# A change to a kernel

A Trainium2 kernel in raw Bass for eight cores. Each change is traced through the code before it is run; then its result is given, and at the end why.

## The inputs

The reference program's inputs, by name, type and shape, before any split over the cores:

~~~text
x: float32 [2, 256, 512]
ctx_2048: float32 [2, 4096, 512]
mask_1xSxS2_ff0: float32 [1, 256, 4096]
L0_xattn_Wq: float32 [512, 2048]
L0_xattn_bq: float32 [2048]
L0_xattn_Wk: float32 [512, 512]
L0_xattn_bk: float32 [512]
L0_xattn_Wv: float32 [512, 512]
L0_xattn_bv: float32 [512]
L0_xattn_Wo: float32 [2048, 512]
L0_xattn_qn_w: float32 [128]
L0_xattn_kn_w: float32 [128]
L0_attn_wq: float32 [512, 512]
L0_attn_wk: float32 [512, 512]
L0_attn_wv: float32 [512, 512]
L0_attn_wo: float32 [512, 512]
L0_attn_lambda_q1: float32 [16]
L0_attn_lambda_k1: float32 [16]
L0_attn_lambda_q2: float32 [16]
L0_attn_lambda_k2: float32 [16]
L0_attn_subln_w: float32 [32]
L0_ffn_w_gate_up: float32 [4096, 512]
L0_ffn_w_proj: float32 [512, 2048]
~~~

## The kernel

This version passes the check below. Parts that the changes do not touch are left out, as marked.

~~~python
from contextlib import ExitStack
import concourse.bass as bass
from concourse import mybir
F32 = mybir.dt.float32
F32R = mybir.dt.float32r
BF16 = mybir.dt.bfloat16
ALU = mybir.AluOpType
ACT = mybir.ActivationFunctionType
AX = mybir.AxisListType
P = 128
BANK = 512
B, S, D = 2, 256, 512
SE = 4096
NH, NKV, HD = 16, 4, 128
GROUP = NH // NKV
DC = D // P
QT = S // P
CORES = 8
SHARE = CORES // B
ROWS = S // SHARE
LN_EPS = 1e-5
PARTS = 4
ER = SE // PARTS
ET = ER // P
ECH = ER // BANK
UNITS = NKV * QT
USC = ECH * GROUP
SCORES = UNITS * USC
STEPS = UNITS * ET
LEAD = USC + GROUP + 2
HUGE = 3.0e38
DH, DE = 16, 32
DHEADS = D // DE
HC = P // DE
LAMBDA_INIT = 0.8 - 0.6 * 2.718281828459045 ** (-0.3 * 12)
H = 4 * D
QG = 64
NG = D // QG
GU_PIECES = 2 * H // P
PIECES = GU_PIECES + DC * (H // BANK)
FT = H // P
FFN_EPS = 2.0 ** -23
class Memory:
    def __init__(self, nc, ctx, tag):
        self.nc, self.ctx, self.tag = nc, ctx, tag
        self.sems = []
        ctx.callback(self.clear)
    def clear(self):
        if self.sems:
            self.nc.clear_and_free_semaphores(self.sems)
            self.nc.all_engine_barrier()
    def sb(self, name, shape, dt=F32):
        return self.ctx.enter_context(self.nc.sbuf_tensor(f"{self.tag}_{name}", shape, dt))
    def ps(self, name, shape=(P, BANK), dt=F32):
        return self.ctx.enter_context(self.nc.psum_tensor(f"{self.tag}_{name}", list(shape), dt))
    def sem(self, name):
        self.sems.append(self.nc.alloc_semaphore(f"{self.tag}_{name}"))
        return self.sems[-1]
def f32(ap):
    return ap.bitcast(F32)
def cross_order():
    order = []
    ternary_lag = {"Qa": 2, "Qb": 6, "Qc": 7, "Qd": 8, "Qe": 11, "Qf": 13}
    def ternary(step):
        for what, lag in ternary_lag.items():
            i, early = divmod(step - lag, 4)
            if early == 0 and 0 <= i < PIECES:
                order.append((what, 0, i))
    early = {47: "C0", 48: "C1", 49: "C2", 50: "K0", 52: "K1", 54: "X0 K2", 56: "V0 C3 X1", 57: "K3", 58: "V1 C4 X2",
             60: "V2 C5 X3", 61: "K4"}
    first = ("C0 M0 C1 L0 K0 D0 M1 K1 V0 w0 X0 C2 V1 w1 C3 G0 K2 G1 C4 X1 w2 G2 Y0 K3 G3 Y1 w3 X2 G4 Y2 G5 Y3 "
             "G6 Y4 V2 G7 Y5 C5 K4 Y6 V3 Y7 X3 I0")
    output_weights = [6, 7, 10, 11, 14, 15, 18, 19, 24, 25, 28, 29, 40, 41, 44, 45]
    late = ("C6 K5 X4 S0 V4 C7 K6 X5 S1 V5 K7 X6 S2 V6 S3 X7 V7 S4 E0 S5 E1 S6 E2 S7 E3 S8 S9 S10 S11 T0 H0 A0 "
            "S12 T1 H1 B0 S13")
    def add(part, text):
        for word in text.split():
            order.append((word[0], part, int(word[1:])))
    exponentials = (0, 1, 3, 4)
    for part in range(PARTS):
        last = part == PARTS - 1
# ... lines 82 to 123 left out
def cross_attention_stage(nc, ident, ident16, neghalf, headeps, ones, p, mask_sb, o, tw, ins, q_dram, ternary_dram,
                          dw, dw_in, diff_inputs):
    d_kT, d_v, d_qm, fold, subs = diff_inputs
    x_dram, context, mask, Wq, bq, Wkv, bk, bv, Wo, ffn_w = (
        ins[n] for n in ("x", "context", "mask", "Wq", "bq", "Wkv", "bk", "bv", "Wo", "ffn_w"))
    order = cross_order()
    with ExitStack() as ctx:
# ... lines 131 to 157 left out
        def take(*shape):
            n = shape[0] * (shape[1] if len(shape) > 1 else 1)
            taken[0] += n
            a = tw[:, taken[0] - n:taken[0]]
            return a if len(shape) == 1 else a.rearrange("p (a b) -> p a b", b=shape[1])
        lam, prod, dots, lexp, ldiff, factor, sub, half1, half, fold1, d_stats, d_mv, d_veps, d_rstd = (
            take(*shape) for shape in ((4, DH), (2, DH), (2,), (2,), (1,), (1,), (1,), (2 * HC,), (2 * HC,), (ROWS,),
                                       (QT, 6), (QT, 2), (QT,), (QT,)))
# ... lines 166 to 181 left out
        rs = m.sb("rs", [P, NKV])
        max_old = m.sb("max_old", [P, UNITS, GROUP])
        max_mid = m.sb("max_mid", [P, UNITS, GROUP])
        max_new = m.sb("max_new", [P, UNITS, GROUP])
        total = m.sb("total", [P, UNITS, GROUP])
        rtotal = m.sb("rtotal", [P, UNITS, GROUP])
        beta = m.sb("beta", [P, UNITS, GROUP])
        part_sum = m.sb("part_sum", [P, 2, GROUP])
        diff = m.sb("diff", [P, 2, GROUP])
        alpha = m.sb("alpha", [P, 2, GROUP])
        tw16 = m.sb("tw16", [P, 3, BANK], BF16)
        tsign = m.sb("tsign", [P, BANK], BF16)
        tabs = m.sb("tabs", [P, NG])
        tscale = m.sb("tscale", [P, 2, NG], BF16)
        tlimit = m.sb("tlimit", [P, NG])
        tbig = m.sb("tbig", [P, BANK], BF16)
        that = m.sb("that", [P, BANK], BF16)
        tr = m.sb("tr", [P, BANK], BF16)
        trT = m.sb("trT", [P, 2, BANK], BF16)
        ps_s = [m.ps(f"ps_s{i}") for i in range(2)]
        ps_pT = [m.ps(f"ps_pT{i}") for i in range(2)]
        ps_oT = m.ps("ps_oT")
        ps_k = m.ps("ps_k")
        ps_v = m.ps("ps_v")
        ps_turn = m.ps("ps_turn")
        d_ps_q = (ps_s[1], ps_oT)
        d_ps_k = (ps_pT[0], ps_s[1])
        d_ps_v = (ps_pT[1], ps_turn)
        ps_y = (ps_k, ps_v)
        w_in = [[m.sem(f"w_in{i}_{c}") for c in range(DC)] for i in range(2)]
        wo_in = m.sem("wo_in")
# ... lines 213 to 293 left out
        d_xn_done = m.sem("d_xn_done")
        d_xT_ps = m.sem("d_xT_ps")
        d_xT_done = m.sem("d_xT_done")
        d_q_ps = m.sem("d_q_ps")
        d_qm_done = m.sem("d_qm_done")
        d_k_ps = m.sem("d_k_ps")
        d_v_ps = m.sem("d_v_ps")
        dve_waited = m.sem("dve_waited")
        tw_in = m.sem("tw_in")
        tw16_done = m.sem("tw16_done")
        tsign_done = m.sem("tsign_done")
        tabsolute_done = m.sem("tabsolute_done")
        tabs_done = m.sem("tabs_done")
        tscale_done = m.sem("tscale_done")
        tlimit_done = m.sem("tlimit_done")
        tbig_done = m.sem("tbig_done")
        tmag_done = m.sem("tmag_done")
        that_done = m.sem("that_done")
        tdelta_done = m.sem("tdelta_done")
        tr_done = m.sem("tr_done")
        trT_ps = m.sem("trT_ps")
        trT_done = m.sem("trT_done")
        t_stored = [m.sem(f"t_stored{i}") for i in range(2)]
        block = ctx.enter_context(nc.Block())
        def heads(a):
            return a.rearrange("p (h d) -> p h d", d=HD)
        def over_heads(a):
            return a.unsqueeze(2).to_broadcast([P, GROUP, HD])
        def grouped(a):
            return a.rearrange("p (g k) -> p g k", k=QG)
        def over_group(a):
            return a.unsqueeze(2).to_broadcast([P, NG, QG])
        @block.sync
        def _(sp):
            def load_context(tile):
                if tile < PARTS * ET:
                    if tile >= 2:
                        sp.wait_ge(cT_lo_done, tile - 1)
                    sp.dma_start(c_in[:, tile % 2, :], context[tile].rearrange("p c n -> p (c n)"))\
                      .then_inc(ctx_in[tile % 2], 16)
            def load_queries(n):
                if n < PARTS * UNITS:
                    sp.wait_ge(s_ps, (n - 1) * USC)
                    if n < 4:
                        sp.wait_ge(q_stored[n % 2], UNITS // 2 * 16)
                    sp.dma_start(f32(q[:, n % 2]), q_dram[n % UNITS].rearrange("a p n -> p a n"))\
                      .then_inc(q_in[n % 2], 16)
            def load_mask(part):
                if part >= 1:
                    sp.wait_ge(scored, part * SCORES)
                else:
                    sp.wait_ge(qb_done, UNITS)
                for t in range(QT):
                    sp.dma_start(mask_sb[:, t, :], mask[t * P:(t + 1) * P, part * ER:(part + 1) * ER])\
                      .then_inc(mask_in, 16)
            def load_ternary(k):
                if k < PIECES:
                    if k >= 1:
                        sp.wait_ge(tw16_done, k)
                    sp.dma_start(tw[:, :], ffn_w[k]).then_inc(tw_in, 16)
            def load_output_weights(pair):
                sp.wait_ge(cT_lo_done, PARTS * ET)
                sp.wait_ge(w_lo_done, 2 * DC + 2 * pair)
                sp.dma_start(wo_raw[:, :, :], Wo[pair]).then_inc(wo_in, 16)
# ... lines 358 to 375 left out
            for what, part, i in order:
# ... lines 377 to 387 left out
                elif what == "S" and i % USC == USC - 1:
# ... lines 389 to 391 left out
                    if i == SCORES - 1 and part == PARTS - 1:
                        sp.wait_ge(scored, PARTS * SCORES)
                        sp.dma_start(dw[0], ins["dweights"][0]).then_inc(dw_in[0], 16)
                        sp.wait_ge(tr_done, PIECES)
                        for k in range(4):
                            sp.dma_start(lam[:, k, :], ins["lambdas"][k].partition_broadcast(P))\
                              .then_inc(d_small_in, 16)
                        sp.dma_start(sub, ins["subln_w"]).then_inc(d_small_in, 16)
                elif what == "X" and part * ET + i == PARTS * ET - 1:
                    load_output_weights(0)
                elif what == "Qa":
                    load_ternary(i + 1)
                elif what == "Qf":
                    sp.wait_ge(trT_done, i + 1)
                    sp.dma_start(ternary_dram[i], trT[:, i % 2, :]).then_inc(t_stored[i % 2], 16)
                elif what == "P" and i % 2 == 1 and i + 1 < NH:
                    load_output_weights((i + 1) // 2)
                elif what == "O" and i == 2 * QT - 1:
                    sp.wait_ge(oF_ps, 2 * QT)
                    for t in range(QT):
                        sp.dma_start(o[:, QT + t, :], x_dram[t]).then_inc(x_again, 16)
                elif what == "T" and part == PARTS - 1 and i == STEPS - ET - 1:
                    sp.wait_ge(pT_ps, PARTS * STEPS - ET)
                    for k in (1, 2):
                        sp.dma_start(dw[k], ins["dweights"][k]).then_inc(dw_in[k], 16)
            for i in range(2):
                sp.wait_ge(t_stored[i], PIECES // 2 * 16)
        @block.tensor
        def _(pe):
            turn_free = []
            v_free = []
            def wait_free(free, sem, count):
                for waited in free:
                    pe.wait_ge(*waited)
                free[:] = [(sem, count)]
            def project(tile, ps, slot, done):
                pe.wait_ge(cT_lo_done, tile + 1)
                n = 0
                for c in range(DC):
                    if tile == 0:
                        pe.wait_ge(w_lo_done, slot * DC + c + 1)
                    for a, w in ((cT_hi, w_hi), (cT_hi, w_lo), (cT_lo, w_hi)):
                        last = nc.tensor.matmul(ps[:, :], a[:, tile % 3, c, :], w[slot][:, c, :],
                                                start=(n == 0), stop=(n == 3 * DC - 1))
                        n += 1
                last.then_inc(done, 1)
            for what, part, i in order:
# ... lines 439 to 475 left out
                elif what == "V":
                    wait_free(v_free, v_lo_done, part * ET + i + 1)
                    project(part * ET + i, ps_v, 1, v_ps)
                elif what == "X":
# ... lines 480 to 503 left out
                elif what == "T":
# ... lines 505 to 511 left out
                    for r in range(GROUP):
                        last = nc.tensor.transpose(ps_pT[n % 2][:, r * P:(r + 1) * P],
                                                   p[:, u % 2, r, e * P:(e + 1) * P], ident[:, :])
                    last.then_inc(pT_ps, 1)
                elif what == "W":
# ... lines 517 to 523 left out
                    for k, (v, w) in enumerate(((v_hi, pT_hi), (v_lo, pT_hi), (v_hi, pT_lo))):
                        last = nc.tensor.matmul(ps_oT[:, :], v[:, e, g * HD:(g + 1) * HD], w[:, n % 2, :],
                                                start=(e == 0 and k == 0), stop=(e == ET - 1 and k == 2))
                    last.then_inc(pv_done, 1)
                elif what == "J":
                    unit = part * UNITS + i
                    pe.wait_ge(oT_done, unit + 1)
                    wait_free(turn_free, oN_done, unit + 1)
                    for r in range(GROUP):
                        last = nc.tensor.transpose(ps_turn[:, r * P:(r + 1) * P], oT[:, r * P:(r + 1) * P],
                                                   ident[:, :])
                    last.then_inc(oN_ps, 1)
                elif what == "Qf":
                    pe.wait_ge(tr_done, i + 1)
                    wait_free(v_free, trT_done, i + 1)
                    for c in range(DC):
                        last = nc.tensor.transpose(ps_v[:, :].bitcast(BF16)[:, c * P:(c + 1) * P],
                                                   tr[:, c * P:(c + 1) * P], ident16[:, :])
                    last.then_inc(trT_ps, 1)
                elif what == "O":
                    pe.wait_ge(joined, part * UNITS + i + 1)
                    wait_free(turn_free, oF_lo_done, i + 1)
                    for r in range(GROUP):
                        last = nc.tensor.transpose(ps_turn[:, r * P:(r + 1) * P], o[:, i, r * HD:(r + 1) * HD],
                                                   ident[:, :])
                    last.then_inc(oF_ps, 1)
                elif what == "Z":
                    g, t = i // QT, i % QT
                    pe.wait_ge(oF_lo_done, i + 1)
                    pe.wait_ge(w_lo_done, 2 * DC + (g + 1) * GROUP)
                    if i < QT:
                        pe.wait_ge(ssq_done, PARTS * ET)
                        for waited in v_free:
                            pe.wait_ge(*waited)
                    for r in range(GROUP):
                        for k, (a, w) in enumerate(((oF_hi, w_hi), (oF_hi, w_lo), (oF_lo, w_hi))):
                            last = nc.tensor.matmul(ps_y[t][:, :], a[:, r * P:(r + 1) * P], w[g % 2][:, r, :],
                                                    start=(g == 0 and r == 0 and k == 0),
                                                    stop=(g == NKV - 1 and r == GROUP - 1 and k == 2))
# ... lines 563 to 606 left out
        def _(act):
            def split(slot):
                for c in range(DC):
                    act.wait_ge(w_in[slot][c], 16)
                    nc.scalar.copy(w_hi[slot][:, c, :], w_raw[slot][:, c, :]).then_inc(w_hi_done, 1)
            for what, part, i in order:
                if what == "M":
                    split(i)
                elif what == "D":
                    for t in range(QT):
                        act.wait_ge(xT_ps, t + 1)
                        nc.scalar.copy(pT_hi[:, t, :], ps_pT[t][:, :]).then_inc(xT_hi_done, 1)
                elif what == "w":
                    act.wait_ge(wq_in[(i + 1) % NKV], 16)
                    if i >= 2:
                        act.wait_ge(q_ps, (i - 1) * QT)
                    for c in range(DC):
                        nc.scalar.copy(wq_hi[i % 2][:, c, :], wq_raw[(i + 1) % NKV][:, c, :]).then_inc(wq_hi_done, 1)
                elif what == "G":
                    act.wait_ge(qb_done, i + 1)
# ... lines 627 to 650 left out
                elif what == "V":
                    tile = part * ET + i
                    act.wait_ge(v_ps, tile + 1)
                    if part >= 1:
                        act.wait_ge(pv_done, part * STEPS - ET + i + 1)
                    nc.scalar.copy(v_hi[:, i, :], ps_v[:, :]).then_inc(v_hi_done, 1)
                elif what == "X":
                    tile = part * ET + i
# ... lines 659 to 672 left out
                elif what == "B":
# ... lines 674 to 677 left out
                    nc.scalar.activation(alpha[:, unit % 2, :], diff[:, unit % 2, :], ACT.Exp).then_inc(alpha_done, 1)
                    nc.scalar.copy(max_old[:, i, :], max_new[:, i, :]).then_inc(max_kept, 1)
                elif what == "H":
                    n = part * STEPS + i
                    act.wait_ge(pT_ps, n + 1)
                    if n >= 2:
                        act.wait_ge(pv_done, n - 1)
                    nc.scalar.copy(pT_hi[:, n % 2, :], ps_pT[n % 2][:, :]).then_inc(pT_hi_done, 1)
                elif what == "U":
                    unit = part * UNITS + i
                    act.wait_ge(pv_done, (unit + 1) * ET)
                    if unit >= 1:
                        act.wait_ge(oN_ps, unit)
                    nc.scalar.copy(oT[:, :], ps_oT[:, :]).then_inc(oT_done, 1)
                elif what == "J" and part < PARTS - 1:
                    unit = part * UNITS + i
                    act.wait_ge(oN_ps, unit + 1)
                    if unit >= 1:
                        act.wait_ge(joined, unit)
                    nc.scalar.copy(oN[:, :], ps_turn[:, :]).then_inc(oN_done, 1)
                elif what == "Qb":
                    act.wait_ge(tw16_done, i + 1)
                    if i >= 1:
                        act.wait_ge(that_done, i)
                    nc.scalar.activation(tbig[:, :], tw16[:, i % 3, :], ACT.Abs).then_inc(tabsolute_done, 1)
                    nc.scalar.activation(tsign[:, :], tw16[:, i % 3, :], ACT.Sign).then_inc(tsign_done, 1)
                elif what == "Qf":
                    act.wait_ge(trT_ps, i + 1)
                    if i >= 2:
                        act.wait_ge(t_stored[i % 2], i // 2 * 16)
                    nc.scalar.copy(trT[:, i % 2, :], ps_v[:, :].bitcast(BF16)[:, 0:BANK]).then_inc(trT_done, 1)
                elif what == "P":
                    g, r = i // GROUP, i % GROUP
                    if g >= 2:
                        act.wait_ge(y_ps, (g - 1) * QT)
                    else:
                        act.wait_ge(v_ps, PARTS * ET)
                    act.wait_ge(wo_in, (i // 2 + 1) * 16)
                    nc.scalar.copy(w_hi[g % 2][:, r, :], wo_raw[:, i % 2, :]).then_inc(w_hi_done, 1)
                elif what == "O":
                    act.wait_ge(oF_ps, i + 1)
                    if i >= 1:
                        act.wait_ge(y_ps, i)
# ... lines 721 to 727 left out
                elif what == "h":
                    act.wait_ge(d_xT_ps, i + 1)
                    nc.scalar.copy(d_xT[:, :, i * P:(i + 1) * P], ps_s[0][:, :].rearrange("p (c n) -> p c n", c=DC))\
                      .then_inc(d_xT_done, 1)
                elif what == "k":
# ... lines 733 to 739 left out
        def _(dve):
            def split(slot):
                for c in range(DC):
                    dve.wait_ge(w_hi_done, slot * DC + c + 1)
                    nc.vector.tensor_tensor(w_lo[slot][:, c, :], w_raw[slot][:, c, :], f32(w_hi[slot][:, c, :]),
                                            ALU.subtract).then_inc(w_lo_done, 1)
            for what, part, i in order:
# ... lines 747 to 846 left out
                elif what == "A":
                    unit = part * UNITS + i
                    dve.wait_ge(scored, (unit + 1) * USC)
                    if unit >= 2:
                        dve.wait_ge(alpha_done, unit - 1)
                    nc.vector.tensor_tensor(diff[:, unit % 2, :], max_new[:, i, :], max_old[:, i, :], ALU.subtract)\
                      .then_inc(diff_done, 1)
                elif what == "H":
                    n = part * STEPS + i
                    dve.wait_ge(pT_hi_done, n + 1)
                    nc.vector.tensor_tensor(pT_lo[:, n % 2, :], ps_pT[n % 2][:, :], f32(pT_hi[:, n % 2, :]),
                                            ALU.subtract).then_inc(pT_lo_done, 1)
                elif what == "Qb":
                    slot = i % 2
                    dve.wait_ge(tw16_done, i + 1)
                    nc.vector.tensor_reduce(tabs[:, :], grouped(tw16[:, i % 3, :]), AX.X, ALU.add,
                                            apply_absolute_value=True).then_inc(tabs_done, 1)
                    dve.wait_ge(tabs_done, i + 1)
                    if i >= 1:
                        dve.wait_ge(tmag_done, i)
                    nc.vector.tensor_scalar(tscale[:, slot, :], tabs[:, :], 1.0 / QG, 1e-8, ALU.mult, ALU.max)\
                      .then_inc(tscale_done, 1)
                    dve.wait_ge(tscale_done, i + 1)
                    nc.vector.tensor_scalar(tlimit[:, :], tscale[:, slot, :], 257.0 / 512.0, None, ALU.mult)\
                      .then_inc(tlimit_done, 1)
                elif what == "Qc":
                    dve.wait_ge(tlimit_done, i + 1)
                    dve.wait_ge(tabsolute_done, i + 1)
                    nc.vector.tensor_tensor(grouped(tbig[:, :]), grouped(tbig[:, :]), over_group(tlimit[:, :]),
                                            ALU.is_gt).then_inc(tbig_done, 1)
                elif what == "Qe":
                    dve.wait_ge(tdelta_done, i + 1)
                    if i >= 1:
                        dve.wait_ge(trT_ps, i)
                    nc.vector.tensor_tensor(tr[:, :], tw16[:, i % 3, :], that[:, :], ALU.add).then_inc(tr_done, 1)
                elif what == "P":
                    slot, r = i // GROUP % 2, i % GROUP
                    dve.wait_ge(w_hi_done, 2 * DC + i + 1)
                    nc.vector.tensor_tensor(w_lo[slot][:, r, :], wo_raw[:, i % 2, :], f32(w_hi[slot][:, r, :]),
                                            ALU.subtract).then_inc(w_lo_done, 1)
                elif what == "U" and part == PARTS - 1:
                    dve.wait_ge(total_done, part * UNITS + i + 1)
                    nc.vector.reciprocal(rtotal[:, i, :], total[:, i, :]).then_inc(rtotal_done, 1)
                elif what == "J" and part == PARTS - 1:
                    unit = part * UNITS + i
                    dve.wait_ge(rtotal_done, i + 1)
                    dve.wait_ge(oN_ps, unit + 1)
# ... lines 894 to 905 left out
                elif what == "c":
                    dve.wait_ge(scored, PARTS * SCORES)
                    dve.wait_ge(tw16_done, PIECES)
                    nc.vector.tensor_reduce(half1, ident[:, :].rearrange("p (j c) -> p j c", c=DH), AX.X, ALU.add)\
                      .then_inc(d_setup, 1)
                    dve.wait_ge(d_setup, 1)
                    nc.vector.tensor_scalar(half, half1, float(DH) ** -0.5, None, ALU.mult).then_inc(d_setup, 1)
                    nc.vector.tensor_tensor(fold1, ident[:, 0:ROWS], ident[:, ROWS:2 * ROWS], ALU.add)\
                      .then_inc(d_setup, 1)
                    dve.wait_ge(d_small_in, 80)
                    nc.vector.tensor_tensor(prod, lam[:, 0:4:2, :], lam[:, 1:4:2, :], ALU.mult).then_inc(d_setup, 1)
                    dve.wait_ge(d_setup, 4)
                    nc.vector.reduce_sum(dots, prod, axis=AX.X).then_inc(d_setup, 1)
                    dve.wait_ge(lexp_done, 1)
                    nc.vector.tensor_tensor(ldiff, lexp[:, 1:2], lexp[:, 0:1], ALU.subtract).then_inc(d_setup, 1)
# ... lines 921 to 924 left out
                    dve.wait_ge(d_setup, 8)
                    nc.vector.tensor_scalar(fold, fold1, factor[:, 0:1], None, ALU.mult).then_inc(d_setup, 1)
                    nc.vector.tensor_scalar(subs, sub, 1.0 - LAMBDA_INIT, None, ALU.mult).then_inc(d_setup, 1)
                elif what == "n":
                    dve.wait_ge(y_ps, UNITS - QT + i + 1)
# ... lines 930 to 939 left out
                elif what == "m":
                    dve.wait_ge(d_q_ps, i + 1)
                    dve.wait_ge(pT_ps, PARTS * STEPS)
                    for j in range(2):
                        nc.vector.tensor_tensor(d_qm[:, 2 * i + j], d_ps_q[i][:, j * ROWS:(j + 1) * ROWS].unsqueeze(1)
                                                .to_broadcast([P, 2 * HC, ROWS]),
                                                half.unsqueeze(2).to_broadcast([P, 2 * HC, ROWS]), ALU.mult)\
                          .then_inc(d_qm_done, 1)
        @block.gpsimd
        def _(pool):
            nc.gpsimd.memset(neghalf[:, :], -0.5).then_inc(ready, 1)
            nc.gpsimd.memset(headeps[:, :], HD * 1e-6).then_inc(ready, 1)
            nc.gpsimd.memset(ones[:, :], 1.0).then_inc(ready, 1)
            nc.gpsimd.memset(ident[:, :], 0.0).then_inc(cleared, 1)
            nc.gpsimd.memset(ident16[:, :], 0.0).then_inc(cleared, 1)
            pool.wait_ge(cleared, 2)
            for a in (ident, ident16):
                nc.gpsimd.affine_select(out=a[:, :], in_=a[:, :], compare_op=ALU.not_equal, fill=1.0, base=0,
                                        pattern=[[-1, P]], channel_multiplier=1).then_inc(ready, 1)
            nc.gpsimd.memset(total[:, :, :], 0.0).then_inc(init_done, 1)
            nc.gpsimd.memset(max_old[:, :, :], HUGE).then_inc(init_done, 1)
            pool.wait_ge(ready, 5)
            for t in range(QT):
                pool.wait_ge(mv_done, t + 1)
                nc.gpsimd.tensor_scalar(veps[:, t:t + 1], mv[:, t, 1:2], LN_EPS, None, ALU.add).then_inc(veps_done, 1)
                pool.wait_ge(veps_done, t + 1)
                nc.gpsimd.tensor_tensor(rstd[:, t:t + 1], veps[:, t:t + 1], neghalf[:, 0:1], ALU.pow)\
                  .then_inc(rstd_done, 1)
            for what, part, i in order:
                if what == "G":
                    slot = i % 2
                    pool.wait_ge(qssq_done, i + 1)
                    nc.gpsimd.tensor_tensor(qvar[:, :], qssq[:, :], headeps[:, 0:GROUP], ALU.add).then_inc(qvar_done, 1)
                    pool.wait_ge(qvar_done, i + 1)
                    nc.gpsimd.tensor_tensor(qrs[:, :], qvar[:, :], neghalf[:, 0:GROUP], ALU.pow).then_inc(qrs_done, 1)
                    pool.wait_ge(qrs_done, i + 1)
                    nc.gpsimd.tensor_tensor(heads(qn[:, slot, :]), heads(qb[:, slot, :]), over_heads(qrs[:, :]),
                                            ALU.mult).then_inc(qn_done, 1)
                elif what == "I":
# ... lines 979 to 1010 left out
                elif what == "J" and part < PARTS - 1:
# ... lines 1012 to 1017 left out
                    nc.gpsimd.tensor_tensor(o[:, i, :], o[:, i, :], oN[:, :], ALU.add).then_inc(joined, 1)
                elif what == "Qa":
                    pool.wait_ge(tw_in, (i + 1) * 16)
                    if i >= 3:
                        pool.wait_ge(tr_done, i - 2)
                    nc.gpsimd.tensor_copy(tw16[:, i % 3, :], tw[:, :]).then_inc(tw16_done, 1)
                elif what == "n":
                    pool.wait_ge(d_mv_done, i + 1)
                    nc.gpsimd.tensor_scalar(d_veps[:, i:i + 1], d_mv[:, i, 1:2], LN_EPS, None, ALU.add)\
                      .then_inc(d_veps_done, 1)
                    pool.wait_ge(d_veps_done, i + 1)
                    nc.gpsimd.tensor_tensor(d_rstd[:, i:i + 1], d_veps[:, i:i + 1], neghalf[:, 0:1], ALU.pow)\
                      .then_inc(d_rstd_done, 1)
                elif what == "Qd":
                    slot = i % 2
                    pool.wait_ge(tbig_done, i + 1)
                    if i >= 1:
                        pool.wait_ge(tr_done, i)
                    nc.gpsimd.tensor_tensor(grouped(that[:, :]), grouped(tbig[:, :]),
                                            over_group(tscale[:, slot, :]), ALU.mult).then_inc(tmag_done, 1)
                    pool.wait_ge(tmag_done, i + 1)
                    pool.wait_ge(tsign_done, i + 1)
                    nc.gpsimd.tensor_tensor(that[:, :], that[:, :], tsign[:, :], ALU.mult).then_inc(that_done, 1)
                    pool.wait_ge(that_done, i + 1)
                    nc.gpsimd.tensor_tensor(that[:, :], that[:, :], tw16[:, i % 3, :], ALU.subtract)\
                      .then_inc(tdelta_done, 1)
def tail_stage(nc, ident, ident16, neghalf, ones, x1, spare, diff_inputs, dw_o_dram, dw_o_in, ternary_dram, out, stored):
    kT, v, qm, fold, subs = diff_inputs
    with ExitStack() as ctx:
        m = Memory(nc, ctx, "t")
        dw_o = m.sb("dw_o", [P, DC, D])
        gu = m.sb("gu", [P, GU_PIECES, DC, P], BF16)
        pr = m.sb("pr", [P, PIECES - GU_PIECES, DC, P], BF16)
        x2_stats = m.sb("x2_stats", [ROWS, 2, 6])
        mv = m.sb("mv", [ROWS, 2])
# ... lines 1053 to 1070 left out
        NB = 4
        HB = FT * ROWS // NB
# ... lines 1073 to 1125 left out
        PAIRS = DHEADS // 2
# ... lines 1127 to 1137 left out
        UT = HB // ROWS
        @block.sync
        def _(sp):
            sp.dma_start(dw_o[:, :, :], dw_o_dram).then_inc(dw_o_in, 16)
            for i in range(4):
                n = GU_PIECES // 4
                sp.dma_start(gu[:, i * n:(i + 1) * n].rearrange("p k c n -> p k (c n)"),
                             ternary_dram[i * n:(i + 1) * n].rearrange("k p n -> p k n")).then_inc(gu_in, 16)
            sp.dma_start(pr[:, :].rearrange("p k c n -> p k (c n)"),
                         ternary_dram[GU_PIECES:PIECES].rearrange("k p n -> p k n")).then_inc(pr_in, 16)
            sp.wait_ge(res_done, 1)
            sp.dma_start(out, res[:, :]).then_inc(stored, 16)
            sp.wait_ge(stored, 16)
        @block.vector
        def _(dve):
            def negated_max(n):
                dve.wait_ge(s_ps, n + 1)
                nc.vector.tensor_reduce(nmax[:, 2 * n:2 * n + 2], ps_s[n % 3][:, :].rearrange("p (h s) -> p h s", h=2),
                                        AX.X, ALU.max, negate=True).then_inc(nmax_done, 1)
            def turning(n):
                dve.wait_ge(exp_done, n + 1)
                nc.vector.reciprocal(rsum[:, 2 * n:2 * n + 2], sums[:, 2 * n:2 * n + 2]).then_inc(rsum_done, 1)
                dve.wait_ge(rsum_done, n + 1)
                nc.vector.tensor_tensor(turn[:, 2 * n:2 * n + 2, :], fold[:, :].unsqueeze(1)
                                        .to_broadcast([P, 2, ROWS]), rsum[:, 2 * n:2 * n + 2].unsqueeze(2)
                                        .to_broadcast([P, 2, ROWS]), ALU.mult).then_inc(turn_done, 1)
            def per_head(a):
                return a.rearrange("p (h e) -> p h e", e=DE)
            def head_norm(i):
                half_heads = slice(i * DHEADS // 2, (i + 1) * DHEADS // 2)
                cols = slice(i * D // 2, (i + 1) * D // 2)
                dve.wait_ge(sq_done, i + 1)
                nc.vector.reduce_sum(ssq[:, half_heads], per_head(sq[:, cols]), axis=AX.X).then_inc(ssq_done, 1)
                dve.wait_ge(ssq_done, i + 1)
                nc.vector.tensor_scalar(var[:, half_heads], ssq[:, half_heads], 1.0 / DE, 1e-5, ALU.mult, ALU.add)\
                  .then_inc(var_done, 1)
# ... lines 1174 to 1205 left out
            def third_part(n, step):
                if n < 0:
                    return
                if step == 0:
                    dve.wait_ge(hb_done[0], n + 1)
                    nc.vector.tensor_tensor(hr[:, n, :], h[:, n, :], hb[0][:, n, :], ALU.subtract).then_inc(hr_done, 1)
                else:
                    dve.wait_ge(hb_done[1], n + 1)
                    nc.vector.tensor_tensor(hb[2][:, n, :], hr[:, n, :], hb[1][:, n, :], ALU.subtract)\
                      .then_inc(hb_done[2], 1)
            for n in range(NB):
                dve.wait_ge(en_done, n + 1)
                nc.vector.tensor_scalar(en1[:, n, :], en[:, n, :], 1.0, None, ALU.add).then_inc(en1_done, 1)
                third_part(n - 1, 0)
                dve.wait_ge(en1_done, n + 1)
# ... lines 1221 to 1237 left out
        def _(pool):
            pool.wait_ge(dw_o_in, 16)
            nc.gpsimd.tensor_scalar(dw_o[:, :, :], dw_o[:, :, :], subs[:, 0:1], None, ALU.mult).then_inc(dw_o_done, 1)
            for i in range(2):
                half_heads = slice(i * DHEADS // 2, (i + 1) * DHEADS // 2)
                pool.wait_ge(var_done, i + 1)
                nc.gpsimd.tensor_tensor(rs[:, half_heads], var[:, half_heads], neghalf[0:ROWS, half_heads], ALU.pow)\
                  .then_inc(rs_done, 1)
            pool.wait_ge(mv_done, 1)
            nc.gpsimd.tensor_scalar(veps[:, :], mv[:, 1:2], LN_EPS, None, ALU.add).then_inc(veps_done, 1)
            pool.wait_ge(veps_done, 1)
            nc.gpsimd.tensor_tensor(rstd[:, :], veps[:, :], neghalf[0:ROWS, 0:1], ALU.pow).then_inc(rstd_done, 1)
            pool.wait_ge(fvar_done, 1)
            nc.gpsimd.tensor_tensor(finv[:, :], fvar[:, :], neghalf[0:ROWS, 0:1], ALU.pow).then_inc(finv_done, 1)
        @block.scalar
        def _(act):
            def exponentials(n):
                act.wait_ge(nmax_done, n + 1)
                for j in range(2):
                    i = 2 * n + j
                    last = nc.scalar.activation(e[:, i, :], ps_s[n % 3][:, j * S:(j + 1) * S], ACT.Exp,
                                                bias=nmax[:, i:i + 1], accum_out=sums[:, i:i + 1])
                last.then_inc(exp_done, 1)
            def unload(n):
                act.wait_ge(cT_ps, n + 1)
                nc.scalar.copy(cT[:, 2 * n:2 * n + 2].rearrange("p h t n -> p (h t n)"),
                               ps_c[n % 2][:, 0:2 * QT * ROWS]).then_inc(cT_done, 1)
            def squares(i):
                act.wait_ge(o_ps, i + 1)
                nc.scalar.activation(sq[:, i * D // 2:(i + 1) * D // 2], ps_o[i][0:ROWS, 0:D // 2], ACT.Square)\
                  .then_inc(sq_done, 1)
            for n in range(PAIRS):
                exponentials(n)
                if n >= 1:
                    unload(n - 1)
                if n == PAIRS // 2 + 1:
                    squares(0)
            unload(PAIRS - 1)
            squares(1)
            for i in range(2):
                act.wait_ge(yT_ps, i + 1)
                nc.scalar.copy(yT[:, i * DC // 2:(i + 1) * DC // 2, :].rearrange("p c n -> p (c n)"),
                               ps_yT[i][:, 0:DC // 2 * ROWS]).then_inc(yT_done, 1)
            act.wait_ge(zT_ps, 1)
            nc.scalar.copy(zb[0][:, :, :].rearrange("p c n -> p (c n)"), ps_zT[:, 0:DC * ROWS]).then_inc(zb_done[0], 1)
            act.wait_ge(zr_done, 1)
            nc.scalar.copy(zb[1][:, :, :], zr[:, :, :]).then_inc(zb_done[1], 1)
            def gate(n):
                act.wait_ge(g_ps, n + 1)
                nc.scalar.activation(en[:, n, :], ps_g[n], ACT.Exp, scale=-1.0).then_inc(en_done, 1)
            def parts(n):
                act.wait_ge(h_done, n + 1)
                nc.scalar.copy(hb[0][:, n, :], h[:, n, :]).then_inc(hb_done[0], 1)
                nc.scalar.activation(hsq[:, n, :], h[:, n, :], ACT.Square).then_inc(hsq_done, 1)
                act.wait_ge(hr_done, n + 1)
                nc.scalar.copy(hb[1][:, n, :], hr[:, n, :]).then_inc(hb_done[1], 1)
            gate(0)
            for n in range(NB):
                if n + 1 < NB:
                    gate(n + 1)
                parts(n)
        @block.tensor
        def _(pe):
            def score(n):
                a = n * 2 // HC
                if n >= 3:
                    pe.wait_ge(exp_done, n - 2)
                for j in range(2):
                    i = (2 * n + j) % HC
                    last = nc.tensor.matmul(ps_s[n % 3][:, j * S:(j + 1) * S],
                                            qm[:, a, 2 * i:2 * i + 2, :].rearrange("p j n -> p (j n)"), kT[:, a, :],
                                            start=True, stop=True)
                last.then_inc(s_ps, 1)
            def transpose(n):
                pe.wait_ge(turn_done, n + 1)
                if n >= 2:
                    pe.wait_ge(cT_done, n - 1)
                for j in range(2):
                    for t in range(QT):
                        k = (j * QT + t) * ROWS
                        last = nc.tensor.matmul(ps_c[n % 2][:, k:k + ROWS], e[:, 2 * n + j, t * P:(t + 1) * P],
                                                turn[:, 2 * n + j, :], start=True, stop=True)
                last.then_inc(cT_ps, 1)
            def weigh(n):
                pe.wait_ge(cT_done, n + 1)
                for j in range(2):
                    i = 2 * n + j
                    for t in range(QT):
                        k = i % (DHEADS // 2) * DE
                        last = nc.tensor.matmul(ps_o[2 * i // DHEADS][0:ROWS, k:k + DE], cT[:, i, t, :],
                                                v[:, t, i * DE:(i + 1) * DE], start=(t == 0), stop=(t == QT - 1))
                if n % (PAIRS // 2) == PAIRS // 2 - 1:
                    last.then_inc(o_ps, 1)
# ... lines 1331 to 1339 left out
            def keep_busy(n):
                for _ in range(n):
                    nc.tensor.matmul(ps_idle[:, 0:P], ident16[:, :], ident16[:, :], start=True, stop=True)
# ... lines 1343 to 1399 left out
def perceiver_layer(nc, ins, out):
    with ExitStack() as ctx:
        m = Memory(nc, ctx, "all")
        ident = m.sb("ident", [P, P])
        ident16 = m.sb("ident16", [P, P], BF16)
# ... lines 1405 to 1420 left out
        q_dram = nc.dram_tensor("q_dram", (UNITS, 2, P, BANK), F32, kind="Internal").ap()
        ternary_dram = nc.dram_tensor("ternary_dram", (PIECES, P, BANK), BF16, kind="Internal").ap()
# ... lines 1423 to 1426 left out
def build_program(nc, shapes):
    ins = {name: nc.dram_tensor(f"in_{name}", shape, F32, kind="ExternalInput").ap() for name, shape in shapes.items()}
    out = nc.dram_tensor("out", (ROWS, D), F32, kind="ExternalOutput").ap()
    perceiver_layer(nc, ins, out)
def kernel(x, ctx_2048, mask_1xSxS2_ff0, L0_xattn_Wq, L0_xattn_bq, L0_xattn_Wk, L0_xattn_bk, L0_xattn_Wv,
           L0_xattn_bv, L0_xattn_Wo, L0_xattn_qn_w, L0_xattn_kn_w, L0_attn_wq, L0_attn_wk, L0_attn_wv, L0_attn_wo,
           L0_attn_lambda_q1, L0_attn_lambda_k1, L0_attn_lambda_q2, L0_attn_lambda_k2, L0_attn_subln_w,
           L0_ffn_w_gate_up, L0_ffn_w_proj):
    import numpy as np
    import concourse.bacc as bacc
    from concourse.bass_utils import run_bass_kernel_spmd
    def chunked(w):
        return np.asarray(w).reshape(DC, P, -1).transpose(1, 0, 2)
    x, mask = np.asarray(x), np.asarray(mask_1xSxS2_ff0)[0]
    proj = np.asarray(L0_ffn_w_proj).reshape(DC, P, DC, BANK).transpose(2, 0, 1, 3)
    shared = {
        "Wq": np.asarray(L0_xattn_Wq).reshape(DC, P, NKV, BANK).transpose(2, 1, 0, 3),
        "bq": np.asarray(L0_xattn_bq),
        "qn_w": np.asarray(L0_xattn_qn_w),
        "kn_w": np.asarray(L0_xattn_kn_w),
        "Wkv": np.stack([chunked(L0_xattn_Wk), chunked(L0_xattn_Wv)]),
        "bk": np.asarray(L0_xattn_bk),
        "bv": np.asarray(L0_xattn_bv).reshape(NKV, P).T,
        "Wo": np.asarray(L0_xattn_Wo).reshape(NH // 2, 2, P, D).transpose(0, 2, 1, 3),
        "dweights": np.stack([chunked(np.asarray(w).T) for w in (L0_attn_wq, L0_attn_wk, L0_attn_wv, L0_attn_wo)]),
        "lambdas": np.stack([np.asarray(l) for l in (L0_attn_lambda_q1, L0_attn_lambda_k1, L0_attn_lambda_q2,
                                                      L0_attn_lambda_k2)]),
        "subln_w": np.tile(np.asarray(L0_attn_subln_w), P // DE).reshape(P, 1),
        "ffn_w": np.concatenate([np.asarray(L0_ffn_w_gate_up).reshape(GU_PIECES, P, D), proj.reshape(-1, P, BANK)]),
    }
    context = [np.asarray(c).reshape(SE // P, P, DC, P).transpose(0, 3, 2, 1) for c in np.asarray(ctx_2048)]
    arrays = []
    for core in range(CORES):
        b, first = core // SHARE, core % SHARE * ROWS
        own = {
            "x": np.roll(x[b], -first, axis=0).reshape(QT, P, D),
            "mask": np.roll(mask, -first, axis=0),
            "context": context[b],
        }
        arrays.append({name: np.ascontiguousarray(a) for name, a in {**shared, **own}.items()})
    nc = bacc.Bacc("TRN2", target_bir_lowering=False, num_devices=1)
    build_program(nc, {name: a.shape for name, a in arrays[0].items()})
    result = run_bass_kernel_spmd(nc, [{f"in_{n}": a for n, a in core.items()} for core in arrays],
                                  core_ids=list(range(CORES)))
    return np.stack([r["out"] for r in result.results]).reshape(B, S, D)
~~~

## The check

Each version is built for the chip and then run in the instruction-level simulator with its race detector on. The run must end, and the outputs must be finite and agree with the reference within bounds. A version can fail by a data race, a semaphore race, a deadlock, NaN or inf, wrong values, a read of memory that it has not written, or a refusal by the build. The simulator fills memory that was never written with NaN and refuses most reads of bytes that still belong to an earlier tile.

## Change 1, to the kernel above

~~~diff
--- before.py
+++ after.py
@@ -60,7 +60,7 @@
     return ap.bitcast(F32)
 def cross_order():
     order = []
-    ternary_lag = {"Qa": 2, "Qb": 6, "Qc": 7, "Qd": 8, "Qe": 11, "Qf": 13}
+    ternary_lag = {"Qa": 2, "Qb": 6, "Qc": 7, "Qd": 9, "Qe": 12, "Qf": 13}
     def ternary(step):
         for what, lag in ternary_lag.items():
             i, early = divmod(step - lag, 4)
@@ -191,13 +191,11 @@
         alpha = m.sb("alpha", [P, 2, GROUP])
         tw16 = m.sb("tw16", [P, 3, BANK], BF16)
         tsign = m.sb("tsign", [P, BANK], BF16)
-        tabs = m.sb("tabs", [P, NG])
-        tscale = m.sb("tscale", [P, 2, NG], BF16)
-        tlimit = m.sb("tlimit", [P, NG])
+        tscale = m.sb("tscale", [P, BANK], BF16)
+        blocks = m.sb("blocks", [P, P], BF16)
         tbig = m.sb("tbig", [P, BANK], BF16)
         that = m.sb("that", [P, BANK], BF16)
-        tr = m.sb("tr", [P, BANK], BF16)
-        trT = m.sb("trT", [P, 2, BANK], BF16)
+        tr = m.sb("tr", [P, 2, BANK], BF16)
         ps_s = [m.ps(f"ps_s{i}") for i in range(2)]
         ps_pT = [m.ps(f"ps_pT{i}") for i in range(2)]
         ps_oT = m.ps("ps_oT")
@@ -303,26 +301,20 @@
         tw16_done = m.sem("tw16_done")
         tsign_done = m.sem("tsign_done")
         tabsolute_done = m.sem("tabsolute_done")
-        tabs_done = m.sem("tabs_done")
+        blocks_done = m.sem("blocks_done")
+        tsum_ps = m.sem("tsum_ps")
         tscale_done = m.sem("tscale_done")
-        tlimit_done = m.sem("tlimit_done")
         tbig_done = m.sem("tbig_done")
         tmag_done = m.sem("tmag_done")
         that_done = m.sem("that_done")
         tdelta_done = m.sem("tdelta_done")
         tr_done = m.sem("tr_done")
-        trT_ps = m.sem("trT_ps")
-        trT_done = m.sem("trT_done")
         t_stored = [m.sem(f"t_stored{i}") for i in range(2)]
         block = ctx.enter_context(nc.Block())
         def heads(a):
             return a.rearrange("p (h d) -> p h d", d=HD)
         def over_heads(a):
             return a.unsqueeze(2).to_broadcast([P, GROUP, HD])
-        def grouped(a):
-            return a.rearrange("p (g k) -> p g k", k=QG)
-        def over_group(a):
-            return a.unsqueeze(2).to_broadcast([P, NG, QG])
         @block.sync
         def _(sp):
             def load_context(tile):
@@ -402,8 +394,8 @@
                 elif what == "Qa":
                     load_ternary(i + 1)
                 elif what == "Qf":
-                    sp.wait_ge(trT_done, i + 1)
-                    sp.dma_start(ternary_dram[i], trT[:, i % 2, :]).then_inc(t_stored[i % 2], 16)
+                    sp.wait_ge(tr_done, i + 1)
+                    sp.dma_start(ternary_dram[i], tr[:, i % 2, :]).then_inc(t_stored[i % 2], 16)
                 elif what == "P" and i % 2 == 1 and i + 1 < NH:
                     load_output_weights((i + 1) // 2)
                 elif what == "O" and i == 2 * QT - 1:
@@ -533,13 +525,12 @@
                         last = nc.tensor.transpose(ps_turn[:, r * P:(r + 1) * P], oT[:, r * P:(r + 1) * P],
                                                    ident[:, :])
                     last.then_inc(oN_ps, 1)
-                elif what == "Qf":
-                    pe.wait_ge(tr_done, i + 1)
-                    wait_free(v_free, trT_done, i + 1)
-                    for c in range(DC):
-                        last = nc.tensor.transpose(ps_v[:, :].bitcast(BF16)[:, c * P:(c + 1) * P],
-                                                   tr[:, c * P:(c + 1) * P], ident16[:, :])
-                    last.then_inc(trT_ps, 1)
+                elif what == "Qc":
+                    pe.wait_ge(tabsolute_done, i + 1)
+                    wait_free(v_free, tscale_done, i + 1)
+                    if i == 0:
+                        pe.wait_ge(blocks_done, 3)
+                    nc.tensor.matmul(ps_v[:, :], blocks[:, :], tbig[:, :], start=True, stop=True).then_inc(tsum_ps, 1)
                 elif what == "O":
                     pe.wait_ge(joined, part * UNITS + i + 1)
                     wait_free(turn_free, oF_lo_done, i + 1)
@@ -701,11 +692,6 @@
                         act.wait_ge(that_done, i)
                     nc.scalar.activation(tbig[:, :], tw16[:, i % 3, :], ACT.Abs).then_inc(tabsolute_done, 1)
                     nc.scalar.activation(tsign[:, :], tw16[:, i % 3, :], ACT.Sign).then_inc(tsign_done, 1)
-                elif what == "Qf":
-                    act.wait_ge(trT_ps, i + 1)
-                    if i >= 2:
-                        act.wait_ge(t_stored[i % 2], i // 2 * 16)
-                    nc.scalar.copy(trT[:, i % 2, :], ps_v[:, :].bitcast(BF16)[:, 0:BANK]).then_inc(trT_done, 1)
                 elif what == "P":
                     g, r = i // GROUP, i % GROUP
                     if g >= 2:
@@ -856,29 +842,21 @@
                     dve.wait_ge(pT_hi_done, n + 1)
                     nc.vector.tensor_tensor(pT_lo[:, n % 2, :], ps_pT[n % 2][:, :], f32(pT_hi[:, n % 2, :]),
                                             ALU.subtract).then_inc(pT_lo_done, 1)
-                elif what == "Qb":
-                    slot = i % 2
-                    dve.wait_ge(tw16_done, i + 1)
-                    nc.vector.tensor_reduce(tabs[:, :], grouped(tw16[:, i % 3, :]), AX.X, ALU.add,
-                                            apply_absolute_value=True).then_inc(tabs_done, 1)
-                    dve.wait_ge(tabs_done, i + 1)
+                elif what == "Qc":
+                    dve.wait_ge(tsum_ps, i + 1)
                     if i >= 1:
                         dve.wait_ge(tmag_done, i)
-                    nc.vector.tensor_scalar(tscale[:, slot, :], tabs[:, :], 1.0 / QG, 1e-8, ALU.mult, ALU.max)\
+                    nc.vector.tensor_scalar(tscale[:, :], ps_v[:, :], 1.0 / QG, 1e-8, ALU.mult, ALU.max)\
                       .then_inc(tscale_done, 1)
+                elif what == "Qd":
                     dve.wait_ge(tscale_done, i + 1)
-                    nc.vector.tensor_scalar(tlimit[:, :], tscale[:, slot, :], 257.0 / 512.0, None, ALU.mult)\
-                      .then_inc(tlimit_done, 1)
-                elif what == "Qc":
-                    dve.wait_ge(tlimit_done, i + 1)
-                    dve.wait_ge(tabsolute_done, i + 1)
-                    nc.vector.tensor_tensor(grouped(tbig[:, :]), grouped(tbig[:, :]), over_group(tlimit[:, :]),
-                                            ALU.is_gt).then_inc(tbig_done, 1)
+                    nc.vector.scalar_tensor_tensor(tbig[:, :], tscale[:, :], 257.0 / 512.0, tbig[:, :], ALU.mult,
+                                                   ALU.is_lt).then_inc(tbig_done, 1)
                 elif what == "Qe":
                     dve.wait_ge(tdelta_done, i + 1)
-                    if i >= 1:
-                        dve.wait_ge(trT_ps, i)
-                    nc.vector.tensor_tensor(tr[:, :], tw16[:, i % 3, :], that[:, :], ALU.add).then_inc(tr_done, 1)
+                    if i >= 2:
+                        dve.wait_ge(t_stored[i % 2], i // 2 * 16)
+                    nc.vector.tensor_tensor(tr[:, i % 2, :], tw16[:, i % 3, :], that[:, :], ALU.add).then_inc(tr_done, 1)
                 elif what == "P":
                     slot, r = i // GROUP % 2, i % GROUP
                     dve.wait_ge(w_hi_done, 2 * DC + i + 1)
@@ -958,7 +936,13 @@
                                         pattern=[[-1, P]], channel_multiplier=1).then_inc(ready, 1)
             nc.gpsimd.memset(total[:, :, :], 0.0).then_inc(init_done, 1)
             nc.gpsimd.memset(max_old[:, :, :], HUGE).then_inc(init_done, 1)
+            nc.gpsimd.memset(blocks[:, :], 0.0).then_inc(blocks_done, 1)
+            pool.wait_ge(blocks_done, 1)
+            for half in range(2):
+                nc.gpsimd.memset(blocks[half * QG:(half + 1) * QG, half * QG:(half + 1) * QG], 1.0)\
+                  .then_inc(blocks_done, 1)
             pool.wait_ge(ready, 5)
+            pool.wait_ge(blocks_done, 3)
             for t in range(QT):
                 pool.wait_ge(mv_done, t + 1)
                 nc.gpsimd.tensor_scalar(veps[:, t:t + 1], mv[:, t, 1:2], LN_EPS, None, ALU.add).then_inc(veps_done, 1)
@@ -1029,12 +1013,10 @@
                     nc.gpsimd.tensor_tensor(d_rstd[:, i:i + 1], d_veps[:, i:i + 1], neghalf[:, 0:1], ALU.pow)\
                       .then_inc(d_rstd_done, 1)
                 elif what == "Qd":
-                    slot = i % 2
                     pool.wait_ge(tbig_done, i + 1)
                     if i >= 1:
                         pool.wait_ge(tr_done, i)
-                    nc.gpsimd.tensor_tensor(grouped(that[:, :]), grouped(tbig[:, :]),
-                                            over_group(tscale[:, slot, :]), ALU.mult).then_inc(tmag_done, 1)
+                    nc.gpsimd.tensor_tensor(that[:, :], tbig[:, :], tscale[:, :], ALU.mult).then_inc(tmag_done, 1)
                     pool.wait_ge(tmag_done, i + 1)
                     pool.wait_ge(tsign_done, i + 1)
                     nc.gpsimd.tensor_tensor(that[:, :], that[:, :], tsign[:, :], ALU.mult).then_inc(that_done, 1)
@@ -1452,7 +1434,8 @@
         "lambdas": np.stack([np.asarray(l) for l in (L0_attn_lambda_q1, L0_attn_lambda_k1, L0_attn_lambda_q2,
                                                       L0_attn_lambda_k2)]),
         "subln_w": np.tile(np.asarray(L0_attn_subln_w), P // DE).reshape(P, 1),
-        "ffn_w": np.concatenate([np.asarray(L0_ffn_w_gate_up).reshape(GU_PIECES, P, D), proj.reshape(-1, P, BANK)]),
+        "ffn_w": np.concatenate([np.asarray(L0_ffn_w_gate_up).reshape(GU_PIECES, P, D), proj.reshape(-1, P, BANK)])
+        .reshape(PIECES, P, DC, P).transpose(0, 3, 2, 1).reshape(PIECES, P, BANK),
     }
     context = [np.asarray(c).reshape(SE // P, P, DC, P).transpose(0, 3, 2, 1) for c in np.asarray(ctx_2048)]
     arrays = []
~~~

### Trace

1. The hunks in order.
 - `ternary_lag`: Qd 8→9, Qe 11→12; the other lags stay.
 - Buffers: `tabs`, `tlimit`, `trT` go; `tscale` becomes [P, 512] bf16 in one slot; `blocks` [P, P] bf16 is new; `tr` gets two slots.
 - Semaphores: `tabs_done`, `tlimit_done`, `trT_ps`, `trT_done` go; `blocks_done`, `tsum_ps` come. `grouped` and `over_group` go.
 - SP Qf: the store reads `tr[:, i % 2]` after `tr_done`.
 - PE: the Qf transposes go; Qc gets one matmul into `ps_v`.
 - ACT: the Qf copy goes.
 - DVE: Qb goes; Qc forms `tscale` from `ps_v`; Qd compares into `tbig`; Qe writes two slots and waits on `t_stored`.
 - Pool: start-up memsets of `blocks`; Qd multiplies flat.
 - Host: `ffn_w` is transposed per piece.

2. Order list. PIECES = 32 + 4·4 = 48. Piece i has Qa at step 4i+2, Qb 4i+6, Qc 4i+7, Qd 4i+9, Qe 4i+12, Qf 4i+13. The lines that call `ternary` are left out, but the largest lag is still 13, so the last Qf stays at step 201 and no step beyond the old range is needed. Qe of piece 47 moves from 199 to 200, still inside that range.

3. Does a wait point at a later place of the list, giving a deadlock?
 - Pool Qa(i) at 4i+2 needs `tr_done` i-2, which is Qe(i-3) at 4i: earlier.
 - ACT Qb(i) at 4i+6 needs `that_done` i, which is Qd(i-1) at 4i+5: earlier.
 - DVE Qc(i) at 4i+7 needs `tmag_done` i, again Qd(i-1) at 4i+5, and `tsum_ps` i+1 from PE at the same place. That PE matmul needs ACT Qb(i) at 4i+6.
 - Pool Qd(i) at 4i+9 needs `tr_done` i, Qe(i-1) at 4i+8, and `tbig_done` from DVE at the same place.
 - DVE Qe(i) at 4i+12 needs Pool's Qd(i) at 4i+9 and the store of Qf(i-2) at 4i+5.
 For i = 0 the conditional waits vanish; for i = 20 the places are 82, 86, 87, 89, 92, 93; for i = 47 they are 190, 194, 195, 197, 200, 201. At equal places the chains run PE→DVE and DVE→Pool, one way each. No cycle.

4. SP's printed wait `sp.wait_ge(tr_done, PIECES)` sits at the last S of the last part. Could Qe(47), one step later than before, fall after it and need SP first? Even then Qe(47) would need only `t_stored[1] >= 368`, the stores through piece 45, whose Qf is at 4·45+13 = 193. The exact place of that S is in left-out lines of `cross_order`. Qf of piece 46 at 197 and of 47 at 201 supply no wait of Qe(47), and DVE, Pool and ACT would still advance, so a shift of one step does not make SP block itself here.

5. `ps_v` sharing. PE Qc runs `wait_free(v_free, tscale_done, i + 1)`, which waits out the previous entry and replaces it. After a V the entry is `(v_lo_done, tile+1)`; after a Qc it is `(tscale_done, i+1)`. Qc's only reader of the bank is the DVE `tensor_scalar`, which increments `tscale_done`. The next V therefore writes after that read. In Z, `for waited in v_free` covers the last user whichever it is. The Trainium skill's PSUM page calls for guarding by bank and quadrant between engines; PE write and DVE read are ordered in both directions. The matmul has `start=True` over 512 fp32 columns, exactly one bank, so nothing stale accumulates.

6. `tbig`. ACT Abs writes it; PE reads after `tabsolute_done`; DVE Qd overwrites it in place. Does DVE, which no longer waits on `tabsolute_done`, race with ACT or PE? `tscale_done` i+1 follows `tsum_ps` i+1, the matmul's own completion, which follows `tabsolute_done` i+1. Both are covered. ACT's next Abs waits `that_done` i+1, which follows `tmag_done` and `tbig_done`. Ordered.

7. `tscale`, now one slot. Its readers are DVE Qd and Pool's first Qd multiply. DVE Qc(i) waits `tmag_done` i, so Pool's read for i-1 is complete; that read followed `tbig_done` i, so DVE's own read is too. DVE Qd waits on `tscale_done` i+1 before reading what its own engine wrote, which matters since the skill's VectorE page says the DRAIN alone does not make such a read safe.

8. `tsign`, `that`, `tw16`. The `tsign` read precedes `that_done` i, on which Sign(i) waits via Qb. `that` is rewritten after `tr_done` i, when Qe(i-1) has read it. `tw16` slot i%3 is refilled after `tr_done` i-2, which follows that piece's subtract, sign product and Abs. The removed DVE Qb reader leaves no gap.

9. `tr`. Slot i%2 is rewritten at i = 2 after `t_stored[0] >= 16`, the full count of store 0; at i = 47 after 23·16 = 368 on `t_stored[1]`. Store i cannot start before `tr_done` i+1, so no later store of the same parity can supply the count. The final SP wait is 24·16 each, as 48 stores give.

10. `blocks`. The full memset raises `blocks_done` to 1, Pool waits, then two 64×64 corners at partitions 0 and 64 raise it to 3. PE waits 3 before its first read. The corners are disjoint. The loop variable `half` shadows the tile `half` only inside the Pool function; the printed user of the tile is DVE "c" and "m", a separate function.

11. Values. Old `trT[q, c*128+p] = tr[p, c*128+q]`. The host now forms [piece, q, c, p], the same final layout. A group of 64 columns in the old piece is q in 0–63 or 64–127 at fixed (c, p), which is a half of the partitions in one column. `blocks.T @ tbig` sums that half and gives the sum to every partition of it. The concatenation has shape (48, 128, 512), so reshaping to (48, 128, 4, 128) fits.

12. Threshold. `(tscale * 257/512) is_lt tbig` equals the old `tbig is_gt tlimit`. A bf16 significand of 8 bits times 257 needs at most 17 bits, exact in fp32. The sum uses bf16 absolute values and exact ones into fp32; only summation order changes, which could move a bf16 rounding in rare groups.

13. Operand legality. The matmul is bf16 by bf16 into fp32 PSUM. `tensor_scalar` has one PSUM input and a bf16 SBUF output. `scalar_tensor_tensor` has two SBUF inputs, both from partition 0. Pool touches only SBUF. The store is bf16 to bf16, no cast, as an SP-issued DMA needs.

14. Space. Added: `tscale` 1024−32, `blocks` 256, `tr` 1024; removed: 32+32+2048. Net is about +160 bytes per partition; the total cannot be formed. Semaphores fall by two.

15. Leftover names. No printed line still uses `tabs`, `tlimit`, `trT` or `grouped`; left-out lines cannot be checked. The riskiest new access is the matmul into the shared `ps_v` at Qc, closed by `wait_free(v_free, tscale_done, i + 1)` with DVE's `tsum_ps` wait. No fault has been found, so a pass is expected, with small remaining risk in memory space and rounding.

Verdict before the run: it passes the check (chance of passing: 89 in 100).

### Result

The version passed the check. It also gave the right result on a Trainium2 chip.

## Why change 1 passed

A near version failed with a data race:

~~~text
RaceCondition: Serialization hazard (Pool instruction with Q7 core 0 writing SBUF partitions 64-79 then Pool instruction with Q7 core 4 writing SBUF partitions 64-79): the earlier instruction is Pool instruction #17 and engine Pool is only synchronized with Pool instructions through #15 when the current instruction issues; two Q7 cores both reading, or both writing, the same 16 SBUF partitions at the same time can corrupt data and hang the Pool engine (seen on trn2 hardware). Make the Pool engine wait for the earlier instruction's completion before it issues the current one.
Earlier instruction:
[cut]
~~~

From that version to this one:

~~~diff
--- before.py
+++ after.py
@@ -943,4 +943,5 @@
                   .then_inc(blocks_done, 1)
             pool.wait_ge(ready, 5)
+            pool.wait_ge(blocks_done, 3)
             for t in range(QT):
                 pool.wait_ge(mv_done, t + 1)
~~~

The delicate place is Pool's start-up. The memset of `blocks[half * QG:(half + 1) * QG, ...]` with `half` = 1 starts at partition 64, so its Q7 core 0 writes partitions 64-79. The next Pool compute instruction, the `tensor_scalar` into `veps[:, t:t + 1]`, starts at partition 0, so its core 4 writes partitions 64-79. The Trainium skill's GPSIMD page says a Pool instruction is no barrier between the Q7 cores. `pool.wait_ge(ready, 5)` and `pool.wait_ge(mv_done, t + 1)` do not cover that corner memset. `pool.wait_ge(blocks_done, 3)` does: the full memset and both corners must have finished.

The near version lacks only that line. Its message has core 0, then core 4, writing 64-79, with Pool synchronized through #15 while the earlier write is #17. The part printed names no lines. The added wait newly covers only the two corners, and of these only the second starts at partition 64, so #17 is that memset; #15 fits the full memset, two Pool compute instructions before it, that `pool.wait_ge(blocks_done, 1)` covers. The two Pool writes touch different tiles, so the deciding rule, taken from the message, concerns cores and partitions, not bytes. The wait on `blocks_done` at 3 in PE holds only PE.

The Qc matmul in `ps_v` is held by `wait_free(v_free, tscale_done, i + 1)` and DVE's wait on `tsum_ps`.

The trace in hindsight. The forecast was right. Steps 3 and 5 to 9 close the ring waits and the bank sharing by printed lines. Step 10 checks `blocks` for Pool's wait at 1, for overlap, for PE's wait and for the name `half`. It names partition 64 but passes over what the change of start partition means on Pool, and over the line `pool.wait_ge(blocks_done, 3)`, where the near version failed, and step 15 names another place as riskiest. Step 4 rested in part on left-out lines of `cross_order`, and step 14 on a space total that cannot be formed. The result settles the doubts on space, summation order and left-out names.

To carry over. When a change adds a Pool instruction that starts at a partition other than 0, check that Pool itself waits for its completion before a Pool instruction with another start partition touches the same 16 partitions in the same way (both reading, or both writing), even in a different tile.
